# A change to a kernel

A Trainium2 kernel in Tile. Each change is traced through the code before it is run; then its result is given, and at the end why.

## The inputs

From the reference program:

~~~python
kernel_name = 'mk_flamingo_gated_d1_seqx_r4_957b65'
~~~

The reference program's inputs, by name, type and shape:

~~~text
x: float32 [4, 512, 512]
ctx_2048: float32 [4, 1601, 512]
g_xattn: float32 [1]
g_ffn: float32 [1]
L0_xattn_q_w: float32 [512, 512]
L0_xattn_q_b: float32 [512]
L0_xattn_k_w: float32 [512, 512]
L0_xattn_k_b: float32 [512]
L0_xattn_v_w: float32 [512, 512]
L0_xattn_v_b: float32 [512]
L0_xattn_k_img_w: float32 [512, 512]
L0_xattn_k_img_b: float32 [512]
L0_xattn_v_img_w: float32 [512, 512]
L0_xattn_v_img_b: float32 [512]
L0_xattn_o_w: float32 [512, 512]
L0_xattn_o_b: float32 [512]
L0_xattn_norm_q_w: float32 [512]
L0_xattn_norm_k_w: float32 [512]
L0_xattn_norm_k_img_w: float32 [512]
L0_ffn_w_gate: float32 [512, 8]
L0_ffn_w_gate_up: float32 [8, 512, 512]
L0_ffn_w_down: float32 [8, 256, 512]
L0_ffn_w_sh_gate_up: float32 [512, 2048]
L0_ffn_w_sh_down: float32 [1024, 512]
~~~

## The kernel

This version passes the check below. Parts that the changes do not touch are left out, as marked.

~~~python
import math
from contextlib import ExitStack
import concourse.bass as bass
import concourse.tile as tile
from concourse import mybir
from concourse.masks import make_identity
from concourse._compat import with_exitstack
F32 = mybir.dt.float32
FPR = mybir.dt.float32r
BF16 = mybir.dt.bfloat16
I32 = mybir.dt.int32
AF = mybir.ActivationFunctionType
ALU = mybir.AluOpType
AX = mybir.AxisListType
PSUM = bass.MemoryType.PSUM
DRAM = bass.MemoryType.DRAM
P = 128
B, L, D = 4, 512, 512
T = B * L
NH, HD = 16, 32
NTXT, NIMG = 1344, 257
NK = NTXT + NIMG
NCC = D // P
NG = 4
# ... lines 25 to 40 stand in the diff
def flamingo_block(ctx: ExitStack, tc: tile.TileContext, a: dict, out: bass.AP, dbg=None):
    nc = tc.nc
    const = ctx.enter_context(tc.tile_pool(name="const", bufs=1))
    dram = ctx.enter_context(tc.tile_pool(name="dram", bufs=1, space=DRAM))
    idf = const.tile([P, P], F32, name="idf")
    make_identity(nc, idf)
    idr = const.tile([P, P], FPR, name="idr")
# ... lines 48 to 57 stand in the diff
        return t
    def split_weight(pool, stage, ap, name, tag=None, cols=D):
        n = ap.shape[1]
        h = pool.tile([P, n, cols], FPR, name=name + "h", tag=(tag or name) + "h")
        l = pool.tile([P, n, cols], FPR, name=name + "l", tag=(tag or name) + "l")
        for c in range(n):
            raw = stage.tile([P, cols], F32, name=f"{name}raw{c}", tag="wraw")
            nc.sync.dma_start(raw, ap[:, c, :])
# ... lines 66 to 122 stand in the diff
        l = wp.tile([P, NCC, P], FPR, name=f"cl{name}", tag="cl")
        nc.sync.dma_start(raw[:, :, :m], ap)
        nc.gpsimd.tensor_scalar(h[:, :, :m], raw[:, :, :m], 1.0, 0.0, ALU.mult, ALU.add)
        nc.vector.tensor_sub(l[:, :, :m], raw[:, :, :m], bc(h[:, :, :m]))
        return h, l
    def layernorm(wp, dst, src, name):
        st = wp.tile([P, 6], F32, name=f"bs{name}", tag="bs")
        mv = wp.tile([P, 2], F32, name=f"mv{name}", tag="mv")
        nc.vector.bn_stats(st, src)
# ... lines 132 to 348 stand in the diff
    NF = FS // P
    Xn = dram.tile([T, D], F32, name="Xn")
    Acc = dram.tile([T, D], F32, name="Acc")
    Xs = dram.tile([NB * P, D], F32, name="Xs")
    Ys = dram.tile([NB * P, D], F32, name="Ys")
    rt = ctx.enter_context(tc.tile_pool(name="rt", bufs=1))
    logits = rt.tile([P, NT, NE], F32, name="logits")
    def tanh_gate(ap, name):
        g = rt.tile([P, 1], F32, name=name)
        nc.gpsimd.dma_start(g, ap.partition_broadcast(P))
        nc.scalar.activation(g, g, AF.Tanh)
        return g
    gx = tanh_gate(a["gx"], "gx")
    gf = tanh_gate(a["gf"], "gf")
    with ExitStack() as s:
        w2 = s.enter_context(tc.tile_pool(name="w2", bufs=1))
        wp = s.enter_context(tc.tile_pool(name="wp2", bufs=2))
        stg = s.enter_context(tc.tile_pool(name="stg2", bufs=2))
        cp = s.enter_context(tc.tile_pool(name="cp", bufs=1))
        cp2 = s.enter_context(tc.tile_pool(name="cp2", bufs=2))
        psp = s.enter_context(tc.tile_pool(name="ps2", bufs=8, space=PSUM))
        zero = w2.tile([P, D], F32, name="zero")
        nc.gpsimd.memset(zero, 0.0)
        for i in range(NB):
            nc.gpsimd.dma_start(Xs[i * P:(i + 1) * P, :], zero)
        Wo = split_weight(w2, stg, a["wo"], "wo")
        Wg = split_weight(w2, stg, a["wg"], "wg", cols=NE)
        Wgu = (w2.tile([P, NCC, 2 * FS], FPR, name="wguh"), w2.tile([P, NCC, 2 * FS], FPR, name="wgul"))
        for j in range(4):
            for c in range(NCC):
                raw = stg.tile([P, D], F32, name=f"wgur{j}_{c}", tag="wraw")
                f = slice(j * D, (j + 1) * D)
                nc.sync.dma_start(raw, a["wsgu"][:, c, f])
                nc.gpsimd.tensor_scalar(Wgu[0][:, c, f], raw, 1.0, 0.0, ALU.mult, ALU.add)
                nc.vector.tensor_sub(Wgu[1][:, c, f], raw, bc(Wgu[0][:, c, f]))
        Wd = split_weight(w2, stg, a["wsd"], "wsd")
        bo = bcast_row(w2, a["bo"], "bo")
        for ch in range(NT // CH):
            xh = cp2.tile([P, NCC, CH * P], FPR, name=f"xh{ch}", tag="xh")
            xl = cp2.tile([P, NCC, CH * P], FPR, name=f"xl{ch}", tag="xl")
            x2 = []
            for k in range(CH):
                t = ch * CH + k
                b, q0 = t // 4, (t % 4) * P
                h, l = load_split(wp, Ad[b].rearrange("(c p) q -> p c q", p=P)[:, :, q0:q0 + P], P, f"o{t}")
                po = psp.tile([P, D], F32, name=f"po{t}", tag="ps")
                mm3(po, h, l, Wo[0], Wo[1], P)
                xt = wp.tile([P, D], F32, name=f"x2i{t}", tag="x2i")
                nc.sync.dma_start(xt, a["x"][t * P:(t + 1) * P, :])
                ob = wp.tile([P, D], F32, name=f"ob{t}", tag="ob")
                nc.vector.tensor_add(ob, po, bo)
                xr = cp2.tile([P, D], F32, name=f"x2{t}", tag=f"x2_{k}")
                nc.vector.scalar_tensor_tensor(xr, ob, gx, xt, ALU.mult, ALU.add)
                x2.append(xr)
                xn = wp.tile([P, D], F32, name=f"xn2{t}", tag="xn2")
                layernorm(wp, xn, xr, f"m{t}")
                nc.sync.dma_start(Xn[t * P:(t + 1) * P, :], xn)
                pt = psp.tile([P, NCC, P], F32, name=f"mt{t}", tag="ps")
                for c in range(NCC):
                    nc.tensor.transpose(pt[:, c, :], xn[:, c * P:(c + 1) * P], idf)
                f = slice(k * P, (k + 1) * P)
                nc.scalar.copy(xh[:, :, f], pt)
                nc.vector.tensor_sub(xl[:, :, f], pt, bc(xh[:, :, f]))
            pl = psp.tile([NE, CH * P], F32, name=f"pl{ch}", tag="ps")
            for c in range(NCC):
                nc.tensor.matmul(pl, Wg[0][:, c, :], xh[:, c, :], start=(c == 0), stop=False)
                nc.tensor.matmul(pl, Wg[1][:, c, :], xh[:, c, :], start=False, stop=False)
                nc.tensor.matmul(pl, Wg[0][:, c, :], xl[:, c, :], start=False, stop=(c == NCC - 1))
            ls = wp.tile([NE, CH * P], F32, name=f"ls{ch}", tag="ls")
            nc.vector.tensor_copy(ls, pl)
            pl2 = psp.tile([P, CH, NE], F32, name=f"plt{ch}", tag="ps")
            for k in range(CH):
                nc.tensor.transpose(pl2[:, k, :], ls[:, k * P:(k + 1) * P], idf[:NE, :NE])
            nc.vector.tensor_copy(logits[:, ch * CH:(ch + 1) * CH, :], pl2)
            ah = cp.tile([P, NF, CH * P], FPR, name=f"ah{ch}", tag="ah")
            al = cp.tile([P, NF, CH * P], FPR, name=f"al{ch}", tag="al")
            for j in range(NF):
                pp2 = []
                for u in range(2):
                    pg = psp.tile([P, CH * P], F32, name=f"pg{ch}_{j}_{u}", tag="ps")
                    f = slice(u * FS + j * P, u * FS + (j + 1) * P)
                    for c in range(NCC):
                        nc.tensor.matmul(pg, Wgu[0][:, c, f], xh[:, c, :], start=(c == 0), stop=False)
                        nc.tensor.matmul(pg, Wgu[1][:, c, f], xh[:, c, :], start=False, stop=False)
                        nc.tensor.matmul(pg, Wgu[0][:, c, f], xl[:, c, :], start=False, stop=(c == NCC - 1))
                    pp2.append(pg)
                sg = wp.tile([P, CH * P], F32, name=f"sg{ch}_{j}", tag="sg")
                nc.scalar.activation(sg, pp2[0], AF.Silu)
                ac = wp.tile([P, CH * P], F32, name=f"ac{ch}_{j}", tag="ac")
                nc.vector.tensor_mul(ac, sg, pp2[1])
                nc.gpsimd.tensor_scalar(ah[:, j, :], ac, 1.0, 0.0, ALU.mult, ALU.add)
                nc.vector.tensor_sub(al[:, j, :], ac, bc(ah[:, j, :]))
            for k in range(CH):
                t = ch * CH + k
                py = psp.tile([P, D], F32, name=f"py{t}", tag="ps")
                mm3(py, ah[:, :, k * P:(k + 1) * P], al[:, :, k * P:(k + 1) * P], Wd[0], Wd[1], P, n=NF)
                acc = wp.tile([P, D], F32, name=f"acc{t}", tag="acc")
                nc.vector.scalar_tensor_tensor(acc, py, gf, x2[k], ALU.mult, ALU.add)
                nc.sync.dma_start(Acc[t * P:(t + 1) * P, :], acc)
    with ExitStack() as s:
        w3 = s.enter_context(tc.tile_pool(name="w3", bufs=1))
        rp = s.enter_context(tc.tile_pool(name="rp", bufs=1))
        bp = s.enter_context(tc.tile_pool(name="bp", bufs=3))
        psp = s.enter_context(tc.tile_pool(name="ps3", bufs=2, space=PSUM))
        We = w3.tile([P, NE, 6, D], F32, name="we")
        for e in range(NE):
            nc.sync.dma_start(We[:, e, 0:NCC, :], a["wgu"][e])
            nc.sync.dma_start(We[:, e, NCC:, :], a["wd"][e])
# ... lines 457 to 463 left out
        nc.vector.tensor_sub(ex, top, top[:, :, 0:1].broadcast_to(shp))
        nc.scalar.activation(ex, ex, AF.Exp)
        z = rp.tile([P, NT], F32, name="z")
        nc.vector.tensor_reduce(z, ex, AX.X, ALU.add)
        nc.vector.reciprocal(z, z)
        nc.vector.tensor_mul(ex, ex, z.unsqueeze(2).broadcast_to(shp))
# ... lines 470 to 472 left out
        nc.vector.tensor_scalar(z2, z2, gf, None, ALU.mult)
        wt = rp.tile([P, NT, 2], F32, name="wt")
        nc.vector.tensor_mul(wt, ex[:, :, 0:2], z2.unsqueeze(2).broadcast_to([P, NT, 2]))
        lane = rp.tile([P, NE], F32, name="lane")
        nc.gpsimd.iota(lane, pattern=[[1, NE]], base=0, channel_multiplier=0, allow_small_or_imprecise_dtypes=True)
# ... lines 478 to 480 left out
        lane_b = lane.unsqueeze(1).broadcast_to(shp)
        for k in range(2):
            nc.vector.tensor_tensor(hot[k], lane_b, idxf[:, :, k:k + 1].broadcast_to(shp), ALU.is_equal)
        mask = rp.tile(shp, F32, name="mask")
        nc.vector.tensor_add(mask, hot[0], hot[1])
        ones = rp.tile([P, P], F32, name="ones")
        nc.gpsimd.memset(ones, 1.0)
        before = rp.tile([P, P], F32, name="before")
        nc.gpsimd.affine_select(before, ones, pattern=[[1, P]], compare_op=ALU.is_gt, fill=0.0, base=0, channel_multiplier=-1)
        pr = psp.tile([P, NT, NE], F32, name="pr", tag="px")
        nc.tensor.matmul(pr, before, mask, start=True, stop=True)
        pn = psp.tile([P, NT, NE], F32, name="pn", tag="px")
        nc.tensor.matmul(pn, ones, mask, start=True, stop=True)
# ... lines 494 to 526 left out
        for t in range(NT):
            xn = bp.tile([P, D], F32, name=f"xs{t}", tag="xs")
# ... lines 529 to 532 left out
        for i in range(NB):
            xb = bp.tile([P, D], F32, name=f"xb{i}", tag="xb")
            nc.sync.dma_start(xb, Xs[i * P:(i + 1) * P, :])
            pt = psp.tile([P, NCC, P], F32, name=f"bt{i}", tag="pt")
            for c in range(NCC):
                nc.tensor.transpose(pt[:, c, :], xb[:, c * P:(c + 1) * P], idf)
            xt = bp.tile([P, NCC, P], F32, name=f"xbt{i}", tag="xbt")
# ... lines 540 to 549 left out
            pa = psp.tile([P, 2, P], F32, name=f"bat{i}", tag="pt")
            for c in range(2):
                nc.tensor.transpose(pa[:, c, :], ac[:, c * P:(c + 1) * P], idf)
            at = bp.tile([P, 2, P], F32, name=f"bact{i}", tag="bact")
# ... lines 554 to 560 left out
        for t in range(NT):
            acc = bp.tile([P, D], F32, name=f"fa{t}", tag="fa")
            nc.sync.dma_start(acc, Acc[t * P:(t + 1) * P, :])
            for k in range(2):
# ... lines 565 to 569 left out
                acc = r
            nc.sync.dma_start(out[t * P:(t + 1) * P, :], acc)
_W = dict(wq="q_w", wk="k_w", wv="v_w", wki="k_img_w", wvi="v_img_w", wo="o_w")
_V = dict(bq="q_b", bk="k_b", bv="v_b", bki="k_img_b", bvi="v_img_b", bo="o_b",
          nq="norm_q_w", nk="norm_k_w", nki="norm_k_img_w")
# ... lines 575 to 585 left out
    a["ctx_txt"] = tiles(ctx[:, NIMG:].reshape(B * NTXT, D))
    a["ctx_img"] = tiles(ctx[:, :2 * P].reshape(B * 2 * P, D))
# ... lines 588 to 615 left out
~~~

## The check

Each version is built for the chip and then run in the instruction-level simulator with its race detector on. The run must end, and the outputs must be finite and agree with the reference within bounds. A version can fail by a data race, a semaphore race, a deadlock, NaN or inf, wrong values, a read of memory that it has not written, or a refusal by the build. The simulator fills memory that was never written with NaN and refuses most reads of bytes that still belong to an earlier tile. Tile gives a tile its slot at its first write; tiles of one tag take their slots in the order in which the code first writes them, while other ready work may be reordered; a deadlock over slots is found when the kernel is built. The race detector takes semaphore waits and drains, with what follows from them, as order. Queue order serves between TensorE's matmuls and transposes, except in the row-tile case below; on another engine it does not order a compute instruction's write after an earlier compute instruction's read, whatever the distance. It also counts as data races, when nothing orders them, two engines on one PSUM bank and 32-partition quadrant, reads included; two matmuls from different row tiles of one tiling mode into one bank and quadrant; and two Pool instructions in which different Q7 cores both read or both write the same 16 partitions, the cores being counted from each operand's start partition. A wait on an engine's compute instruction covers its earlier compute instructions. Most reads of SBUF or PSUM bytes last written under another tensor's name are refused, padding included.

## Change 1, to the kernel above

~~~diff
--- before.py
+++ after.py
@@ -25,16 +25,18 @@
 NE, FI, FS = 8, 256, 1024
 QEPS, LEPS = 1e-6, 1e-5
 HALF = 336
+CUTS = [11, 15, 18, 21, 24, 27, 30, 32, 35, 38, 40, 42] + [42] * 5
+NP = [2] * 16
+P_BUFS = 12
 KT = [(i * P, min(P, NK - i * P)) for i in range((NK + P - 1) // P)]
 def bc(ap):
     return ap.bitcast(F32)
 def merge(*streams):
-    live = [[iter(g), n, 0] for g, n in streams if n > 0]
+    live = [[iter(g), n, 0.0, lo, hi] for g, n, lo, hi in streams if n > 0]
     while live:
-        s = min(live, key=lambda e: (e[2] + 1) / e[1])
+        s = min(live, key=lambda e: e[3] + (e[4] - e[3]) * e[2] / e[1])
         try:
-            next(s[0])
-            s[2] += 1
+            s[2] += next(s[0])
         except StopIteration:
             live.remove(s)
 @with_exitstack
@@ -48,10 +50,423 @@
     nc.vector.tensor_copy(idr, idf)
     mhalf = const.tile([P, 1], F32, name="mhalf")
     nc.gpsimd.memset(mhalf, -0.5)
+    ones = const.tile([P, HD], F32, name="ones")
+    nc.gpsimd.memset(ones, 1.0)
     Kd = [dram.tile([2, D, NK], F32, name=f"Kd{b}") for b in range(B)]
     Vd = [dram.tile([NK, D], F32, name=f"Vd{b}") for b in range(B)]
     Qd = [dram.tile([2, D, L], F32, name=f"Qd{b}") for b in range(B)]
     Ad = [dram.tile([D, L], F32, name=f"Ad{b}") for b in range(B)]
+    def split(h, l, src, heng=None, leng=None):
+        nc.gpsimd.tensor_scalar(h, src, 1.0, 0.0, ALU.mult, ALU.add)
+        (leng or nc.vector).tensor_sub(l, src, bc(h))
+    def mm3(ps, xh, xl, w, m, n=NCC, step=3):
+        for c in range(n):
+            wh, wl = w[c]
+            nc.tensor.matmul(ps, xh[:, c, :m], wh, start=(c == 0), stop=False)
+            nc.tensor.matmul(ps, xh[:, c, :m], wl, start=False, stop=False)
+            nc.tensor.matmul(ps, xl[:, c, :m], wh, start=False, stop=(c == n - 1))
+            yield 648.0
+    def run(g):
+        for _ in g:
+            pass
+    with ExitStack() as s:
+        sb = s.enter_context(tc.tile_pool(name="sb", bufs=1))
+        ps = s.enter_context(tc.tile_pool(name="ps", bufs=1, space=PSUM))
+        BUFS = dict(cr=2, ch=2, cl=2, kf=2, kn=2, kh=2, kl=2, vf=2, sq=1, p=P_BUFS, qst=2, vg=2, cs=1, jk=2,
+                    st=2, s=3, av=1, m=2, at=2, fin=3, x=2)
+        def tl(pool, shape, dt, name, tag):
+            return pool.tile(shape, dt, name=name, tag=tag, bufs=BUFS.get(tag, 2))
+        def row(dst, ap):
+            nc.gpsimd.dma_start(dst, ap.partition_broadcast(P))
+        def load_weight(ap, name, place):
+            w = []
+            for c in range(NCC):
+                raw = tl(sb, [P, D], F32, f"{name}r{c}", "cr")
+                nc.sync.dma_start(raw, ap[:, c, :])
+                h, l = place(c)
+                split(h, l, raw)
+                w.append((h, l))
+            return w
+        NKS = 8
+        vec = sb.tile([P, 3, D], F32, name="vec", tag="vec")
+        bk, bv, nk = (vec[:, i, :] for i in range(3))
+        def in_slots(name, tags):
+            ts = [tl(sb, [P, 4, D], FPR, f"{name}{i}", t) for i, t in enumerate(tags)]
+            return lambda c: (ts[0][:, c, :], ts[1][:, c, :])
+        kslot = {}
+        def in_kst(base):
+            def place(c):
+                r = []
+                for j in range(2):
+                    n = base + 2 * c + j
+                    if n // 3 not in kslot:
+                        kslot[n // 3] = tl(sb, [P, 3, D], FPR, f"wi{n // 3}", f"K{n // 3}")
+                    r.append(kslot[n // 3][:, n % 3, :])
+                return r
+            return place
+        def in_p(name):
+            def place(c):
+                return [tl(sb, [P, D], FPR, f"{name}{c}_{j}", "p") for j in range(2)]
+            return place
+        for t in [f"K{i}" for i in range(NKS)] + ["W0", "W1", "W2", "W3", "vec", "veca", "vecq"]:
+            BUFS[t] = 1
+        def kv_load(ap, m, name):
+            raw = tl(sb, [P, NCC, P], F32, f"cr{name}", "cr")
+            h = tl(sb, [P, NCC, P], FPR, f"ch{name}", "ch")
+            l = tl(sb, [P, NCC, P], FPR, f"cl{name}", "cl")
+            nc.sync.dma_start(raw[:, :, :m], ap)
+            split(h[:, :, :m], l[:, :, :m], raw[:, :, :m])
+            return h, l
+        def proj_norm(xhl, m, W, bias, name, ptag):
+            pk = tl(ps, [P, D], F32, f"pk{name}", ptag)
+            yield from mm3(pk[:m], *xhl, W, m)
+            kf = tl(sb, [P, D], F32, f"kf{name}", "kf")
+            nc.vector.tensor_add(kf[:m], pk[:m], bias[:m])
+            yield 50.0
+            sq = tl(sb, [P, D], BF16, f"sq{name}", "sq")
+            ss = tl(sb, [P, 3], F32, f"ss{name}", "ss")
+            nc.scalar.activation(sq[:m], kf[:m], AF.Square, accum_out=ss[:m, 0:1])
+            yield 50.0
+            nc.gpsimd.tensor_scalar(ss[:m, 1:2], ss[:m, 0:1], 1.0 / D, QEPS, ALU.mult, ALU.add)
+            nc.gpsimd.tensor_tensor(ss[:m, 2:3], ss[:m, 1:2], mhalf[:m], ALU.pow)
+            return kf, ss
+        def norm_store(kf, ss, m, wnorm, dests, name, ptag):
+            kn = tl(sb, [P, D], F32, f"kn{name}", "kn")
+            nc.vector.scalar_tensor_tensor(kn[:m], kf[:m], ss[:m, 2:3], wnorm[:m], ALU.mult, ALU.mult)
+            yield 50.0
+            pt = tl(ps, [P, NCC, P], F32, f"pt{name}", ptag)
+            for c in range(NCC):
+                nc.tensor.transpose(pt[:, c, :m], kn[:m, c * P:(c + 1) * P], idf[:m, :m])
+            kh = tl(sb, [P, NCC, P], FPR, f"kh{name}", "kh")
+            kl = tl(sb, [P, NCC, P], FPR, f"kl{name}", "kl")
+            nc.scalar.copy(kh[:, :, :m], pt[:, :, :m])
+            yield 430.0
+            nc.vector.tensor_sub(kl[:, :, :m], pt[:, :, :m], bc(kh[:, :, :m]))
+            for dst, d0, s0, n in dests:
+                for i, src in ((0, kh), (1, kl)):
+                    nc.sync.dma_start(
+                        dst[i].rearrange("(c p) k -> p c k", p=P)[:, :, d0:d0 + n],
+                        bc(src[:, :, s0:s0 + n]))
+            yield 50.0
+        def v_project(xhl, m, W, bias, dests, name, ptag):
+            pv = tl(ps, [P, D], F32, f"pv{name}", ptag)
+            yield from mm3(pv[:m], *xhl, W, m)
+            vf = tl(sb, [P, D], F32, f"vf{name}", "vf")
+            nc.vector.tensor_add(vf[:m], pv[:m], bias[:m])
+            for dst, d0, s0, n in dests:
+                nc.sync.dma_start(dst[d0:d0 + n, :], vf[s0:s0 + n, :])
+            yield 50.0
+        def layernorm(dst, src, name):
+            st = tl(sb, [P, 6], F32, f"bs{name}", "bs")
+            mv = tl(sb, [P, 4], F32, f"mv{name}", "mv")
+            nc.vector.bn_stats(st, src)
+            nc.vector.bn_aggr(mv[:, 0:2], st)
+            yield 50.0
+            nc.gpsimd.tensor_scalar(mv[:, 2:3], mv[:, 1:2], 1.0, LEPS, ALU.mult, ALU.add)
+            nc.gpsimd.tensor_tensor(mv[:, 3:4], mv[:, 2:3], mhalf, ALU.pow)
+            yield 50.0
+            nc.vector.tensor_scalar(dst, src, mv[:, 0:1], mv[:, 3:4], ALU.subtract, ALU.mult)
+        class KV:
+            def __init__(self, ap, m, name, wk_, wv_, vecs, dk, dv, tags=("m", "m", "m")):
+                self.__dict__.update(ap=ap, m=m, name=name, wk=wk_, wv=wv_, vecs=vecs, dk=dk, dv=dv, tags=tags)
+            def prepare(self):
+                self.x = kv_load(self.ap, self.m, self.name)
+                yield 0.0
+            def multiply(self):
+                self.kf = yield from proj_norm(self.x, self.m, self.wk, self.vecs[0], "k" + self.name, self.tags[0])
+                yield from v_project(self.x, self.m, self.wv, self.vecs[1], self.dv, "v" + self.name, self.tags[1])
+            def finish(self):
+                yield from norm_store(*self.kf, self.m, self.vecs[2], self.dk, "k" + self.name, self.tags[2])
+        class Q:
+            def __init__(self, t, w, vecs, tags):
+                self.__dict__.update(t=t, w=w, vecs=vecs, tags=tags)
+            def prepare(self):
+                t = self.t
+                xt = tl(sb, [P, D], F32, f"x{t}", "x")
+                nc.sync.dma_start(xt, a["x"][t * P:(t + 1) * P, :])
+                xn = tl(sb, [P, D], F32, f"xn{t}", "at")
+                yield from layernorm(xn, xt, f"q{t}")
+                yield 50.0
+                pt = tl(ps, [P, NCC, P], F32, f"xt{t}", self.tags[3])
+                for c in range(NCC):
+                    nc.tensor.transpose(pt[:, c, :], xn[:, c * P:(c + 1) * P], idf)
+                h = tl(sb, [P, NCC, P], FPR, f"qh{t}", "ch")
+                l = tl(sb, [P, NCC, P], FPR, f"ql{t}", "cl")
+                nc.scalar.copy(h, pt)
+                yield 430.0
+                nc.vector.tensor_sub(l, pt, bc(h))
+                self.x = (h, l)
+            def multiply(self):
+                self.kf = yield from proj_norm(self.x, P, self.w, self.vecs[0], f"q{self.t}", self.tags[0])
+            def finish(self):
+                dq = [(Qd[self.t // 4], (self.t % 4) * P, 0, P)]
+                yield from norm_store(*self.kf, P, self.vecs[1], dq, f"q{self.t}", self.tags[2])
+        def txt_job(t, tags=("m", "m", "m")):
+            k0, k1 = t * P, (t + 1) * P
+            dk, dv = [], []
+            for b in range(B):
+                lo, hi = max(k0, b * NTXT), min(k1, (b + 1) * NTXT)
+                if lo < hi:
+                    dk.append((Kd[b], lo - b * NTXT, lo - k0, hi - lo))
+                    dv.append((Vd[b], lo - b * NTXT, lo - k0, hi - lo))
+            return KV(a["ctx_txt"][t], P, f"t{t}", Wk, Wv, (bk, bv, nk), dk, dv, tags)
+        Wki = load_weight(a["wki"], "wki", in_kst(0))
+        veca = tl(sb, [P, 3, D], F32, "veca", "veca")
+        for i, n in enumerate(("bki", "bvi", "nki")):
+            row(veca[:, i, :], a[n])
+        Wvi = load_weight(a["wvi"], "wvi", in_kst(8))
+        Wq = load_weight(a["wq"], "wq", in_p("wq"))
+        vecq = tl(sb, [P, 2, D], F32, "vecq", "vecq")
+        row(vecq[:, 0, :], a["bq"])
+        row(vecq[:, 1, :], a["nq"])
+        nc.vector.tensor_scalar(vecq[:, 1, :], vecq[:, 1, :], 1.0 / math.sqrt(HD), None, ALU.mult)
+        Wk = load_weight(a["wk"], "wk", in_slots("wk", ("W0", "W1")))
+        Wv = load_weight(a["wv"], "wv", in_slots("wv", ("W2", "W3")))
+        for i, n in enumerate(("bk", "bv", "nk")):
+            row(vec[:, i, :], a[n])
+        tags = ("s", "st", "m", "av")
+        kvs = []
+        for t in range(9):
+            if t < 8:
+                m, ap = P, a["ctx_img"][t]
+                dk = [(Kd[t // 2], NTXT + (t % 2) * P, 0, P)]
+                dv = [(Vd[t // 2], NTXT + (t % 2) * P, 0, P)]
+            else:
+                m, ap = B, a["ctx_odd"]
+                dk = [(Kd[b], NK - 1, b, 1) for b in range(B)]
+                dv = [(Vd[b], NK - 1, b, 1) for b in range(B)]
+            kvs.append(KV(ap, m, f"i{t}", Wki, Wvi, [veca[:, i, :] for i in range(3)], dk, dv, tags))
+        kvs += [txt_job(t, tags) for t in range(CUTS[0])]
+        qs = [Q(t, Wq, [vecq[:, i, :] for i in range(2)], tags) for t in range(T // P)]
+        jobs = []
+        while kvs or qs:
+            if kvs:
+                jobs.append(kvs.pop(0))
+            if qs:
+                jobs.append(qs.pop(0))
+        n = len(jobs)
+        run(jobs[0].prepare())
+        for i in range(n + 1):
+            st = []
+            if i < n:
+                st.append((jobs[i].multiply(), 5300.0 if isinstance(jobs[i], KV) else 2700.0, 0.0, 1.0))
+            if i >= 1:
+                st.append((jobs[i - 1].finish(), 530.0, 0.7, 1.0))
+            if i + 1 < n:
+                st.append((jobs[i + 1].prepare(), 600.0, 0.0, 0.6))
+            merge(*st)
+        Kst = [tl(sb, [100, NK + 1], FPR, f"Kst{i}", f"K{i}") for i in range(NKS)]
+        one = [tl(sb, [2, NK], F32, f"one{i}", "vg") for i in range(2)]
+        for i, (lo, hi) in enumerate(((0, NTXT), (NTXT, NK))):
+            nc.gpsimd.memset(one[i], 0.0)
+            nc.gpsimd.memset(one[i][:, lo:hi], 1.0)
+        for k in Kst:
+            nc.vector.tensor_scalar(k[:, NK:], idf[:100, 0:1], 0.0, None, ALU.mult)
+            for i in range(2):
+                nc.sync.dma_start(bc(k[96 + 2 * i:98 + 2 * i, :NK]), one[i])
+        groups = {}
+        def load_group(i):
+            b, g = divmod(i, NG)
+            q = tl(sb, [100, NG, L], FPR, f"qst{i}", "qst")
+            for r, hl in ((0, 0), (1, 0), (2, 1)):
+                nc.sync.dma_start(
+                    bc(q[32 * r:32 * r + 32]),
+                    Qd[b][hl, g * P:(g + 1) * P, :].rearrange("(h d) q -> d h q", d=HD))
+            ks = []
+            for h in range(NG):
+                k = Kst[(i * NG + h) % NKS]
+                r0 = g * P + h * HD
+                for r, hl in ((0, 0), (1, 1), (2, 0)):
+                    nc.sync.dma_start(bc(k[32 * r:32 * r + 32, :NK]), Kd[b][hl, r0:r0 + HD, :])
+                ks.append(k)
+            v = tl(sb, [P, len(KT), P], F32, f"vg{i}", "vg")
+            nf = NK // P
+            nc.sync.dma_start(v[:, :nf, :], Vd[b][:nf * P, g * P:(g + 1) * P].rearrange("(t p) d -> p t d", p=P))
+            nc.sync.dma_start(v[:NK - nf * P, nf, :], Vd[b][nf * P:, g * P:(g + 1) * P])
+            groups[i] = (q, ks, v)
+        CHK = [(0, 448), (448, 448), (896, 448), (NTXT, NIMG)]
+        def scores(i):
+            q, ks, v = groups[i]
+            ne = NG - NP[i]
+            nm = tl(sb, [P, NG, 4, 3], F32, f"nm{i}", "nm")
+            mx = tl(sb, [P, NG, 4, 2], F32, f"mx{i}", "mx")
+            dd = tl(sb, [P, NG, 4, 3], F32, f"dd{i}", "dd")
+            ds = tl(sb, [P, NG, 4, 2], F32, f"ds{i}", "ds")
+            cc = tl(sb, [P, 4, NG, 2, 2], FPR, f"cc{i}", "cc")
+            pend = []
+            def shift(h0, h1):
+                if h0 >= h1:
+                    return
+                hs = slice(h0, h1)
+                nc.vector.tensor_reduce(mx[:, hs, :, 0], nm[:, hs], AX.X, ALU.min)
+                src = mx
+                if h1 <= ne:
+                    t = tl(sb, [P, NG, 4, 3], F32, f"tt{i}_{h0}", "tt")
+                    nc.vector.tensor_sub(t[:, hs], mx[:, hs, :, 0:1].broadcast_to([P, h1 - h0, 4, 3]), nm[:, hs])
+                    yield 100.0
+                    nc.scalar.activation(t[:, hs], t[:, hs], AF.Exp)
+                    yield 100.0
+                    nc.vector.tensor_mul(t[:, hs], t[:, hs], dd[:, hs])
+                    nc.vector.tensor_reduce(ds[:, hs, :, 0], t[:, hs], AX.X, ALU.add)
+                    yield 100.0
+                    nc.scalar.activation(ds[:, hs], ds[:, hs], AF.Ln)
+                    yield 100.0
+                    nc.vector.tensor_sub(ds[:, hs], mx[:, hs], ds[:, hs])
+                    src = ds
+                d4 = src[:, hs].rearrange("p h t k -> p t h k")
+                nc.vector.tensor_copy(cc[:, :, hs, :, 0], d4)
+                nc.vector.tensor_sub(cc[:, :, hs, :, 1], d4, bc(cc[:, :, hs, :, 0]))
+            for h in range(NG):
+                for t in range(4):
+                    lhsT = q[0:96, h, t * P:(t + 1) * P]
+                    for c, (k0, n) in enumerate(CHK):
+                        pt = tl(ps, [P, 512], F32, f"s{i}_{h}_{t}_{c}", "s")
+                        w = n + (n & 1)
+                        nc.tensor.matmul(pt[:, :w], lhsT, ks[h][0:96, k0:k0 + w], start=True, stop=True)
+                        m_out = nm[:, h, t, c:c + 1] if c < 3 else mx[:, h, t, 1:2]
+                        nc.vector.tensor_reduce(m_out, pt[:, :n], AX.X, ALU.max, negate=True)
+                        while pend:
+                            pend.pop()()
+                        if h < ne:
+                            def f(pt=pt, n=n, m_out=m_out, d_out=dd[:, h, t, c:c + 1] if c < 3 else ds[:, h, t, 1:2],
+                                  nm_=f"j{i}_{h}_{t}_{c}"):
+                                jk = tl(sb, [P, 448], BF16, nm_, "jk")
+                                nc.scalar.activation(jk[:, :n], pt[:, :n], AF.Exp, bias=m_out, accum_out=d_out)
+                            pend.append(f)
+                        yield w / 2.37
+                if h == ne - 1:
+                    while pend:
+                        pend.pop()()
+                    yield 50.0
+                    yield from shift(0, ne)
+            yield 50.0
+            yield from shift(ne, NG)
+            yield 200.0
+            pc = tl(ps, [16, L], FPR, f"pc{i}", "m")
+            for t in range(4):
+                nc.tensor.transpose(pc[:, t * P:(t + 1) * P], cc[:, t].rearrange("p h k s -> p (h k s)"), idr)
+            cs = tl(sb, [16, L], FPR, f"cs{i}", "cs")
+            nc.vector.tensor_copy(cs, bc(pc))
+            for h in range(NG):
+                nc.sync.dma_start(bc(q[96:100, h, :]), bc(cs[4 * h:4 * h + 4, :]))
+            yield 230.0
+        NF_ = NTXT // P
+        ORDER = list(range(NF_ + 1, len(KT))) + [NF_] + list(range(NF_))
+        MID = NTXT - NF_ * P
+        def attend(i):
+            b, g = divmod(i, NG)
+            q, ks, v = groups.pop(i)
+            ne = NG - NP[i]
+            pheads = range(ne, NG)
+            av = tl(ps, [P, L], F32, f"av{i}", "av")
+            acc_i, acc_t = {}, {}
+            yi = tl(sb, [P, L], F32, f"yi{i}", "fin") if ne < NG else None
+            state = dict(started=set())
+            def mm(h, kt, p, r0, r1, stop):
+                k = (h, "t" if (h >= ne and r0 < MID and kt == NF_) or kt < NF_ else "i") if h >= ne else (h, "")
+                nc.tensor.matmul(av[HD * h:HD * h + HD], v[r0:r1, kt, HD * h:HD * h + HD], p[r0:r1],
+                                 start=k not in state["started"], stop=stop)
+                state["started"].add(k)
+            def weigh(kt, kw, pt):
+                for h in range(NG):
+                    if h < ne:
+                        mm(h, kt, pt[h], 0, kw, kt == ORDER[-1])
+                    elif kt == NF_:
+                        mm(h, kt, pt[h], MID, P, True)
+                        state["mid"] = pt
+                    else:
+                        if kt == 0:
+                            mm(h, NF_, state["mid"][h], 0, MID, False)
+                        mm(h, kt, pt[h], 0, kw, kt == ORDER[-1])
+                for h in pheads:
+                    if kt == ORDER[0]:
+                        acc_i[h] = pt[h]
+                    elif kt > NF_:
+                        nc.gpsimd.tensor_add(acc_i[h][:kw], acc_i[h][:kw], pt[h][:kw])
+                    elif kt == NF_:
+                        nc.gpsimd.tensor_add(acc_i[h][MID:], acc_i[h][MID:], pt[h][MID:])
+                    elif kt == 0:
+                        acc_t[h] = pt[h]
+                        nc.gpsimd.tensor_add(acc_t[h][:MID], acc_t[h][:MID], state["mid"][h][:MID])
+                    else:
+                        nc.gpsimd.tensor_add(acc_t[h], acc_t[h], pt[h])
+                if kt == NF_ and ne < NG:
+                    nc.vector.tensor_copy(yi[HD * ne:], av[HD * ne:])
+            prev = None
+            exps = []
+            for kt in ORDER:
+                k0, kw = KT[kt]
+                pt = []
+                for h in range(NG):
+                    st = tl(ps, [P, L], F32, f"st{i}_{kt}_{h}", "st")
+                    nc.tensor.matmul(st[:kw], ks[h][0:100, k0:k0 + kw], q[0:100, h, :], start=True, stop=True)
+                    p = tl(sb, [P, L], F32, f"p{i}_{kt}_{h}", "p")
+                    while exps:
+                        exps.pop()()
+                    exps.append(lambda p=p, st=st, kw=kw: nc.scalar.activation(p[:kw], st[:kw], AF.Exp))
+                    pt.append(p)
+                    yield 216.0
+                if prev:
+                    weigh(*prev)
+                    yield 940.0
+                prev = (kt, kw, pt)
+            exps.pop()()
+            yield 100.0
+            weigh(*prev)
+            at = tl(sb, [P, L], F32, f"at{i}", "at")
+            nc.vector.tensor_copy(at, av)
+            yield 940.0
+            post.append(finish(i, at, yi, acc_i, acc_t, ne))
+        def finish(i, at, yi, acc_i, acc_t, ne):
+            b, g = divmod(i, NG)
+            if ne < NG:
+                r0 = HD * ne
+                z = [tl(ps, [P, L], F32, f"z{i}_{k}", "m") for k in range(2)]
+                for h in range(ne, NG):
+                    for k, acc in enumerate((acc_t, acc_i)):
+                        nc.tensor.matmul(z[k][HD * h:HD * h + HD], ones, acc[h], start=True, stop=True)
+                yield 940.0
+                rs = []
+                for k in range(2):
+                    r = tl(sb, [P, L], F32, f"rz{i}_{k}", "fin")
+                    nc.scalar.activation(r[r0:], z[k][r0:], AF.Ln)
+                    rs.append(r)
+                for r in rs:
+                    nc.scalar.activation(r[r0:], r[r0:], AF.Exp, scale=-1.0)
+                yield 300.0
+                nc.vector.tensor_mul(at[r0:], at[r0:], rs[0][r0:])
+                nc.vector.tensor_mul(yi[r0:], yi[r0:], rs[1][r0:])
+                nc.vector.tensor_add(at[r0:], at[r0:], yi[r0:])
+            nc.sync.dma_start(Ad[b][g * P:(g + 1) * P, :], at)
+            yield 50.0
+        def chain(*gs):
+            for g in gs:
+                yield from g
+        def jobs_stream(js):
+            for j in js:
+                yield from j.prepare()
+                yield from j.multiply()
+                yield from j.finish()
+        post = []
+        load_group(0)
+        run(scores(0))
+        n = B * NG
+        for i in range(n):
+            ATT = 13 * (4 * 216 + 940) + 100.0
+            streams = [(attend(i), ATT, 0.0, 1.0)]
+            if i + 1 < n:
+                load_group(i + 1)
+                streams.append((scores(i + 1), 16 * (3 * 189 + 109) + 1000.0, 0.08, 0.9))
+            if post:
+                streams.append((post.pop(), 1290.0, 0.02, 0.25))
+            js = [txt_job(t) for t in range(CUTS[i], CUTS[i + 1])]
+            if js:
+                streams.append((jobs_stream(js), 5950.0 * len(js), 0.0, 1.0))
+            merge(*streams)
+        run(post.pop())
+    if dbg is not None:
+        for b in range(B):
+            nc.sync.dma_start(dbg[b], Ad[b])
     def bcast_row(pool, ap, name, tag=None):
         t = pool.tile([P, ap.shape[-1]], F32, name=name, tag=tag or name)
         nc.gpsimd.dma_start(t, ap.partition_broadcast(P))
@@ -66,57 +481,12 @@
             nc.gpsimd.tensor_scalar(h[:, c, :], raw, 1.0, 0.0, ALU.mult, ALU.add)
             nc.vector.tensor_sub(l[:, c, :], raw, bc(h[:, c, :]))
         return h, l
-    def mm3(ps, xh, xl, wh, wl, m, n=NCC):
-        for c in range(n):
-            nc.tensor.matmul(ps, xh[:, c, :m], wh[:, c, :], start=(c == 0), stop=False)
-            nc.tensor.matmul(ps, xh[:, c, :m], wl[:, c, :], start=False, stop=False)
-            nc.tensor.matmul(ps, xl[:, c, :m], wh[:, c, :], start=False, stop=(c == n - 1))
     def rsqrt_small(pool, v, scale, eps, name):
         t = pool.tile([P, 1], F32, name=name + "t", tag="rs_t")
         r = pool.tile([P, 1], F32, name=name, tag="rs_r")
         nc.gpsimd.tensor_scalar(t, v, scale, eps, ALU.mult, ALU.add)
         nc.gpsimd.tensor_tensor(r, t, mhalf, ALU.pow)
         return r
-    def norm_project(wp, psp, trp, xh, xl, m, W, bias, wnorm, dests, name):
-        pk = psp.tile([P, D], F32, name=f"pk{name}", tag="proj")
-        mm3(pk[:m], xh, xl, W[0], W[1], m)
-        yield
-        kf = wp.tile([P, D], F32, name=f"kf{name}", tag="kf")
-        nc.vector.tensor_add(kf[:m], pk[:m], bias[:m])
-        sq = wp.tile([P, D], BF16, name=f"sq{name}", tag="sq")
-        ss = wp.tile([P, 1], F32, name=f"ss{name}", tag="ss")
-        nc.scalar.activation(sq[:m], kf[:m], AF.Square, accum_out=ss[:m])
-        r = rsqrt_small(wp, ss[:m], 1.0 / D, QEPS, f"r{name}") if m == P else None
-        if r is None:
-            t = wp.tile([P, 1], F32, name=f"rt{name}", tag="rs_t")
-            r = wp.tile([P, 1], F32, name=f"r{name}", tag="rs_r")
-            nc.gpsimd.tensor_scalar(t[:m], ss[:m], 1.0 / D, QEPS, ALU.mult, ALU.add)
-            nc.gpsimd.tensor_tensor(r[:m], t[:m], mhalf[:m], ALU.pow)
-        kn = wp.tile([P, D], F32, name=f"kn{name}", tag="kn")
-        nc.vector.scalar_tensor_tensor(kn[:m], kf[:m], r[:m], wnorm[:m], ALU.mult, ALU.mult)
-        yield
-        pt = trp.tile([P, NCC, P], F32, name=f"pt{name}", tag="proj")
-        for c in range(NCC):
-            nc.tensor.transpose(pt[:, c, :m], kn[:m, c * P:(c + 1) * P], idf[:m, :m])
-        kh = wp.tile([P, NCC, P], FPR, name=f"kh{name}", tag="kh")
-        kl = wp.tile([P, NCC, P], FPR, name=f"kl{name}", tag="kl")
-        nc.scalar.copy(kh[:, :, :m], pt[:, :, :m])
-        nc.vector.tensor_sub(kl[:, :, :m], pt[:, :, :m], bc(kh[:, :, :m]))
-        for dst, d0, s0, n in dests:
-            for i, src in ((0, kh), (1, kl)):
-                nc.sync.dma_start(
-                    dst[i].rearrange("(c p) k -> p c k", p=P)[:, :, d0:d0 + n],
-                    bc(src[:, :, s0:s0 + n]),
-                )
-        yield
-    def v_project(wp, psp, xh, xl, m, W, bias, dests, name):
-        pv = psp.tile([P, D], F32, name=f"pv{name}", tag="proj")
-        mm3(pv[:m], xh, xl, W[0], W[1], m)
-        vf = wp.tile([P, D], F32, name=f"vf{name}", tag="vf")
-        nc.vector.tensor_add(vf[:m], pv[:m], bias[:m])
-        for dst, d0, s0, n in dests:
-            nc.sync.dma_start(dst[d0:d0 + n, :], vf[s0:s0 + n, :])
-        yield
     def load_split(wp, ap, m, name):
         raw = wp.tile([P, NCC, P], F32, name=f"cr{name}", tag="cr")
         h = wp.tile([P, NCC, P], FPR, name=f"ch{name}", tag="ch")
@@ -132,217 +502,11 @@
         nc.vector.bn_aggr(mv, st)
         r = rsqrt_small(wp, mv[:, 1:2], 1.0, LEPS, f"lr{name}")
         nc.vector.tensor_scalar(dst, src, mv[:, 0:1], r, ALU.subtract, ALU.mult)
-    def transpose_split(wp, psp, src, name, hdst=None, ldst=None):
-        pt = psp.tile([P, NCC, P], F32, name=f"xt{name}", tag="proj")
-        for c in range(NCC):
-            nc.tensor.transpose(pt[:, c, :], src[:, c * P:(c + 1) * P], idf)
-        if hdst is None:
-            hdst = wp.tile([P, NCC, P], FPR, name=f"xh{name}", tag="xh")
-            ldst = wp.tile([P, NCC, P], FPR, name=f"xl{name}", tag="xl")
-        nc.scalar.copy(hdst, pt)
-        nc.vector.tensor_sub(ldst, pt, bc(hdst))
-        return hdst, ldst
-    with ExitStack() as s:
-        w0 = s.enter_context(tc.tile_pool(name="w0", bufs=1))
-        stg = s.enter_context(tc.tile_pool(name="stg", bufs=3))
-        wp = s.enter_context(tc.tile_pool(name="wp0", bufs=3))
-        psp = s.enter_context(tc.tile_pool(name="ps0", bufs=5, space=PSUM))
-        trp = s.enter_context(tc.tile_pool(name="ps0t", bufs=3, space=PSUM))
-        Wki = split_weight(w0, stg, a["wki"], "wki")
-        Wvi = split_weight(w0, stg, a["wvi"], "wvi")
-        Wq = split_weight(w0, stg, a["wq"], "wq")
-        bki = bcast_row(w0, a["bki"], "bki")
-        bvi = bcast_row(w0, a["bvi"], "bvi")
-        nki = bcast_row(w0, a["nki"], "nki")
-        bq = bcast_row(w0, a["bq"], "bq")
-        nq0 = bcast_row(w0, a["nq"], "nq0")
-        nq = w0.tile([P, D], F32, name="nq")
-        nc.vector.tensor_scalar(nq, nq0, 1.0 / math.sqrt(HD), None, ALU.mult)
-        for t in range(9):
-            if t < 8:
-                m, ap = P, a["ctx_img"][t]
-                dk = [(Kd[t // 2], NTXT + (t % 2) * P, 0, P)]
-                dv = [(Vd[t // 2], NTXT + (t % 2) * P, 0, P)]
-            else:
-                m, ap = B, a["ctx_odd"]
-                dk = [(Kd[b], NK - 1, b, 1) for b in range(B)]
-                dv = [(Vd[b], NK - 1, b, 1) for b in range(B)]
-            h, l = load_split(wp, ap, m, f"i{t}")
-            for _ in norm_project(wp, psp, trp, h, l, m, Wki, bki, nki, dk, f"ik{t}"):
-                pass
-            for _ in v_project(wp, psp, h, l, m, Wvi, bvi, dv, f"iv{t}"):
-                pass
-        for t in range(T // P):
-            xt = wp.tile([P, D], F32, name=f"x{t}", tag="x")
-            nc.sync.dma_start(xt, a["x"][t * P:(t + 1) * P, :])
-            xn = wp.tile([P, D], F32, name=f"xn{t}", tag="xn")
-            layernorm(wp, xn, xt, f"q{t}")
-            h, l = transpose_split(wp, trp, xn, f"q{t}")
-            dq = [(Qd[t // 4], (t % 4) * P, 0, P)]
-            for _ in norm_project(wp, psp, trp, h, l, P, Wq, bq, nq, dq, f"q{t}"):
-                pass
-    with ExitStack() as s:
-        kp = s.enter_context(tc.tile_pool(name="kp", bufs=1))
-        NKS = 9
-        Kst = [kp.tile([100, NK + 1], FPR, name=f"Kst{i}") for i in range(NKS)]
-        with tc.tile_pool(name="onep", bufs=1) as onep:
-            one = onep.tile([2, 2, NK], F32, name="one")
-            nc.vector.memset(one, 0.0)
-            nc.vector.memset(one[:, 0, :NTXT], 1.0)
-            nc.vector.memset(one[:, 1, NTXT:], 1.0)
-            for k in Kst:
-                nc.vector.tensor_scalar(k[:, NK:], idf[:100, 0:1], 0.0, None, ALU.mult)
-                nc.sync.dma_start(bc(k[96:98, :NK]), one[:, 0, :])
-                nc.sync.dma_start(bc(k[98:100, :NK]), one[:, 1, :])
-        w1 = s.enter_context(tc.tile_pool(name="w1", bufs=1))
-        stg = s.enter_context(tc.tile_pool(name="stg1", bufs=2))
-        wp = s.enter_context(tc.tile_pool(name="wp1", bufs=2))
-        gp = s.enter_context(tc.tile_pool(name="gp", bufs=2))
-        pp = s.enter_context(tc.tile_pool(name="pp", bufs=9))
-        sp = s.enter_context(tc.tile_pool(name="sp", bufs=2))
-        ps_s = s.enter_context(tc.tile_pool(name="ps_s", bufs=2, space=PSUM))
-        ps_t = s.enter_context(tc.tile_pool(name="ps_t", bufs=2, space=PSUM))
-        ps_a = s.enter_context(tc.tile_pool(name="ps_a", bufs=1, space=PSUM))
-        ps_m = s.enter_context(tc.tile_pool(name="ps_m", bufs=1, space=PSUM))
-        Wk = split_weight(w1, stg, a["wk"], "wk")
-        Wv = split_weight(w1, stg, a["wv"], "wv")
-        bk = bcast_row(w1, a["bk"], "bk")
-        bv = bcast_row(w1, a["bv"], "bv")
-        nk = bcast_row(w1, a["nk"], "nk")
-        def txt_tiles(t0, t1):
-            for t in range(t0, t1):
-                h, l = load_split(wp, a["ctx_txt"][t], P, f"t{t}")
-                k0, k1 = t * P, (t + 1) * P
-                dk, dv = [], []
-                for b in range(B):
-                    lo, hi = max(k0, b * NTXT), min(k1, (b + 1) * NTXT)
-                    if lo < hi:
-                        dk.append((Kd[b], lo - b * NTXT, lo - k0, hi - lo))
-                        dv.append((Vd[b], lo - b * NTXT, lo - k0, hi - lo))
-                yield from norm_project(wp, ps_m, ps_m, h, l, P, Wk, bk, nk, dk, f"k{t}")
-                yield from v_project(wp, ps_m, h, l, P, Wv, bv, dv, f"v{t}")
-        groups = {}
-        def load_group(i):
-            b, g = divmod(i, NG)
-            q = gp.tile([100, NG, L], FPR, name=f"qst{i}", tag="qst")
-            for r, hl in ((0, 0), (1, 0), (2, 1)):
-                nc.sync.dma_start(
-                    bc(q[32 * r:32 * r + 32]),
-                    Qd[b][hl, g * P:(g + 1) * P, :].rearrange("(h d) q -> d h q", d=HD),
-                )
-            ks = []
-            for h in range(NG):
-                k = Kst[(i * NG + h) % NKS]
-                r0 = g * P + h * HD
-                for r, hl in ((0, 0), (1, 1), (2, 0)):
-                    nc.sync.dma_start(bc(k[32 * r:32 * r + 32, :NK]), Kd[b][hl, r0:r0 + HD, :])
-                ks.append(k)
-            v = gp.tile([P, len(KT), P], F32, name=f"vg{i}", tag="vg")
-            nf = NK // P
-            nc.sync.dma_start(
-                v[:, :nf, :],
-                Vd[b][:nf * P, g * P:(g + 1) * P].rearrange("(t p) d -> p t d", p=P),
-            )
-            nc.sync.dma_start(v[:NK - nf * P, nf, :], Vd[b][nf * P:, g * P:(g + 1) * P])
-            groups[i] = (q, ks, v)
-        def scores(i):
-            q, ks, v = groups[i]
-            nm = sp.tile([P, NG, 4, 3], F32, name=f"nm{i}", tag="nm")
-            mx = sp.tile([P, NG, 4, 2], F32, name=f"mx{i}", tag="mx")
-            dd = sp.tile([P, NG, 4, 3], F32, name=f"dd{i}", tag="dd")
-            ds = sp.tile([P, NG, 4, 2], F32, name=f"ds{i}", tag="ds")
-            for h in range(NG):
-                for t in range(4):
-                    lhsT = q[0:96, h, t * P:(t + 1) * P]
-                    for c in range(3):
-                        ps = ps_s.tile([P, 2, 512], F32, name=f"s{i}_{h}_{t}_{c}", tag="s")
-                        jk = sp.tile([P, 2, HALF], BF16, name=f"j{i}_{h}_{t}_{c}", tag="jk")
-                        if c < 2:
-                            for j in range(2):
-                                k0 = (2 * c + j) * HALF
-                                nc.tensor.matmul(ps[:, j, :HALF], lhsT, ks[h][0:96, k0:k0 + HALF],
-                                                 start=True, stop=True)
-                            src, junk = ps[:, :, :HALF], jk
-                            m_out, d_out = nm[:, h, t, c:c + 1], dd[:, h, t, c:c + 1]
-                            axis = AX.XY
-                        else:
-                            nc.tensor.matmul(ps[:, 0, :NIMG + 1], lhsT, ks[h][0:96, NTXT:NK + 1],
-                                             start=True, stop=True)
-                            src, junk = ps[:, 0, :NIMG], jk[:, 0, :NIMG]
-                            m_out, d_out = mx[:, h, t, 1:2], ds[:, h, t, 1:2]
-                            axis = AX.X
-                        nc.vector.tensor_reduce(m_out, src, axis, ALU.max, negate=True)
-                        nc.scalar.activation(junk, src, AF.Exp, bias=m_out, accum_out=d_out)
-                    yield
-            tt = sp.tile([P, NG, 4, 2], F32, name=f"tt{i}", tag="tt")
-            nc.vector.tensor_tensor(mx[:, :, :, 0], nm[:, :, :, 0], nm[:, :, :, 1], ALU.min)
-            nc.vector.tensor_sub(tt, mx[:, :, :, 0:1].broadcast_to([P, NG, 4, 2]), nm[:, :, :, 0:2])
-            nc.scalar.activation(tt, tt, AF.Exp)
-            nc.vector.tensor_mul(tt, tt, dd[:, :, :, 0:2])
-            nc.vector.tensor_add(ds[:, :, :, 0], tt[:, :, :, 0], tt[:, :, :, 1])
-            nc.scalar.activation(ds, ds, AF.Ln)
-            nc.vector.tensor_sub(ds, mx, ds)
-            cc = sp.tile([P, 4, NG, 2, 2], FPR, name=f"cc{i}", tag="cc")
-            dst = ds.rearrange("p h t k -> p t h k")
-            nc.vector.tensor_copy(cc[:, :, :, :, 0], dst)
-            nc.vector.tensor_sub(cc[:, :, :, :, 1], dst, bc(cc[:, :, :, :, 0]))
-            pc = ps_m.tile([16, L], FPR, name=f"pc{i}", tag="proj")
-            for t in range(4):
-                nc.tensor.transpose(pc[:, t * P:(t + 1) * P],
-                                    cc[:, t].rearrange("p h k s -> p (h k s)"), idr)
-            cs = sp.tile([16, L], FPR, name=f"cs{i}", tag="cs")
-            nc.vector.tensor_copy(cs, bc(pc))
-            for h in range(NG):
-                nc.scalar.dma_start(bc(q[96:100, h, :]), bc(cs[4 * h:4 * h + 4, :]))
-            yield
-        def attend(i):
-            b, g = divmod(i, NG)
-            q, ks, v = groups.pop(i)
-            av = ps_a.tile([P, L], F32, name=f"av{i}", tag="av")
-            pend = None
-            def weigh(kt, kw, ps):
-                for h in range(NG):
-                    nc.tensor.matmul(av[HD * h:HD * h + HD], v[:kw, kt, HD * h:HD * h + HD], ps[h][:kw],
-                                     start=(kt == 0), stop=(kt == len(KT) - 1))
-            for kt, (k0, kw) in enumerate(KT):
-                pt = []
-                for h in range(NG):
-                    st = ps_t.tile([P, L], F32, name=f"st{i}_{kt}_{h}", tag="st")
-                    nc.tensor.matmul(st[:kw], ks[h][0:100, k0:k0 + kw], q[0:100, h, :], start=True, stop=True)
-                    p = pp.tile([P, L], F32, name=f"p{i}_{kt}_{h}", tag="p")
-                    nc.scalar.activation(p[:kw], st[:kw], AF.Exp)
-                    pt.append(p)
-                    yield
-                if pend:
-                    weigh(*pend)
-                pend = (kt, kw, pt)
-            weigh(*pend)
-            at = gp.tile([P, L], F32, name=f"at{i}", tag="at")
-            nc.vector.tensor_copy(at, av)
-            nc.sync.dma_start(Ad[b][g * P:(g + 1) * P, :], at)
-            yield
-        last = [11, 21, 32, 42]
-        for _ in txt_tiles(0, last[0]):
-            pass
-        load_group(0)
-        for _ in scores(0):
-            pass
-        n = B * NG
-        for i in range(n):
-            streams = [(attend(i), 53)]
-            if i + 1 < n:
-                load_group(i + 1)
-                streams.append((scores(i + 1), 17))
-            b, g = divmod(i, NG)
-            if b + 1 < B:
-                lo, hi = last[b], last[b + 1]
-                cuts = [lo + (hi - lo) * j // (NG - 1) for j in range(NG)] + [hi]
-                if g < NG - 1:
-                    streams.append((txt_tiles(cuts[g], cuts[g + 1]), 4 * (cuts[g + 1] - cuts[g])))
-            merge(*streams)
-    if dbg is not None:
-        for b in range(B):
-            nc.sync.dma_start(dbg[b], Ad[b])
+    def mm3(ps, xh, xl, wh, wl, m, n=NCC):
+        for c in range(n):
+            nc.tensor.matmul(ps, xh[:, c, :m], wh[:, c, :], start=(c == 0), stop=False)
+            nc.tensor.matmul(ps, xh[:, c, :m], wl[:, c, :], start=False, stop=False)
+            nc.tensor.matmul(ps, xl[:, c, :m], wh[:, c, :], start=False, stop=(c == n - 1))
     NT = T // P
     NB = 2 * T // P + NE - 1
     CH = 2
~~~

### Trace

1. Hunks in order.
- Constants: `CUTS`, `NP = [2] * 16`, `P_BUFS = 12`; `merge` now orders streams by yielded cost.
- Large insertion: const tile `ones`; one SBUF pool `sb` and one PSUM pool `ps` with per-tag `BUFS`; image weights placed in tags `K0..K5`, `Wq` in tag `p`; prologue jobs; `Kst` (8 tiles); new `scores`, `attend` (Pool accumulators `acc_i`, `acc_t` held in `p` tiles), `finish` deferred through `post`.
- Removal of the old `mm3`, `norm_project`, `v_project`.
- Removal of the old prologue and attention; old `mm3` defined again for the later phases.

2. PSUM. Tags in `ps`: `s` 3, `st` 2, `av` 1, `m` 2. Each tile is one bank, 8 banks in total. It fits exactly.

3. SBUF per partition, bytes. `cr`, `ch`, `cl`, `kf`, `kn`, `kh`, `kl`, `vf`, `at`, `x`: 10 × 4096 = 40960. `sq` 1024. `p` 12 × 2048 = 24576. `qst` 2 × 8192 = 16384. `vg` 2 × 6656 = 13312. `cs` 2048. `jk` 1792. `fin` 6144. `K0..K7`: 1602 × 4 = 6408, about 6432 padded, × 8 = 51456. `W0..W3` 32768. `vec`, `veca` 12288, `vecq` 4096. Sum 206848. Small tags (`ss`, `bs`, `mv`, `nm`, `mx`, `dd`, `ds`, `cc`, `tt`) add about 2 × (32+32+32+192+128+192+128+256+192) = 2368. `const` adds 512+512+32+128 = 1184. Total about 210400 against about 212992 usable. It fits with roughly 2.5 KiB left, subject to padding.

4. Weight placement. `in_kst(0)` uses n = 0..7 and `in_kst(8)` n = 8..15, so `kslot` keys run 0..5, with `K2` shared by both weights at different columns. The last readers are the nine image jobs in the prologue, traced before `Kst` is first written, so those slots are released. `Wq` takes 8 of the 12 `p` slots and is last read by the Q jobs, before any `attend`. No cycle here.

5. Text tile availability. Batch 0 needs text rows 0..1343, tiles 0..10, covered by `CUTS[0] = 11`. `load_group(4)` is called at i = 3, after iterations 0..2 have traced tiles up to `CUTS[3] = 21`; batch 1 ends at row 2688 = 21 × 128. `load_group(8)` at i = 7 needs 31.5 tiles, `CUTS[7] = 32`. `load_group(12)` at i = 11 needs 42, `CUTS[11] = 42`. The list has 17 entries, and i + 1 reaches 16. The reads are covered.

6. `p` slots inside `attend(0)`. `ne = 2`, `NF_ = 10`, `ORDER = [11, 12, 10, 0, ..., 9]`, `MID = 64`. `weigh(prev)` is traced after the next trip's tiles, except that the last Exp of that trip is pending in `exps`.
- kt = 11: four tiles; h2 and h3 become `acc_i`, held until `finish`.
- kt = 0 trip: live are 2 `acc_i`, 4 of kt 10, 4 of kt 0, which makes 10.
- kt = 1 trip: 2 `acc_i`, 2 `state["mid"]`, 4 of kt 0, and 3 of kt 1 written before `weigh(0)`: 11, at most 12.
- Later trips: 4 accumulators, 4 previous, 4 current: 12, with the twelfth written after `weigh(prev)` is traced.
Within one group the count stays at 12 or below.

7. `p` slots across groups. Can `attend(1)` starve while `finish(0)` still holds 4 accumulators? `finish` runs as stream `(post.pop(), 1290.0, 0.02, 0.25)`. `attend` starts at key 0 and each 216 adds 216/23552 = 0.009; after three yields the key is 0.0275, above 0.02, so the `z` matmuls, last readers of `acc_t` and `acc_i`, are traced after three score matmuls. At that point 4 + 2 or 3 slots are live. The tiles are written in code order and take free slots, so the four are released early. This closes.

8. Tag `m` (2 banks) at i = 1, where `finish(0)`, `jobs_stream` and later `scores(2)` share it. The job stream has n = 5950 × 3 = 17850 (tiles 15..17). Order of tracing: `attend` first step (key 0, first in the list), then the job at key 0: `prepare` yields 0.0, then `proj_norm` writes `pk` (tag `m`) with c = 0 and yields 648, key 0.036. `attend` advances to 0.0275. `finish` at 0.02 runs: `z[0]` is first written by the h = 2, k = 0 matmul, `z[1]` by the next one.

9. Live `m` tiles at that point: `pk`, `z[0]`, `z[1]`, three for two slots. `z[1]` must wait for a release. `z[0]` is released only after `nc.scalar.activation(r[r0:], z[k][r0:], AF.Ln)`, which follows the h = 3 matmul into `z[0]`. `pk` is released after its c = 1..3 matmuls and `tensor_add(kf[:m], pk[:m], bias[:m])`. These are traced after the `z` matmuls but do not depend on them: they need only `ch`, `cl`, `Wk`, `bk`. Other ready work may be reordered, so Tile can run either chain ahead of the waiting write. The first writes stay in code order `pk`, `z[0]`, `z[1]`. No slot cycle is forced; the next `m` tile `pv` waits for `z[0]` or `z[1]`, whose Ln reads need `fin` slots.

10. Tag `fin` (3 slots). `yi(0)` and two `rz` make three. `yi(1)` is first written at `weigh(10)`, in the kt = 0 trip after about 3 × 1804 − 940 + 864 + 940, key above 0.2; `finish` keys are 0.02, 0.188, 0.241, so the final `tensor_add(at[r0:], ...)` is due at 0.241. In `attend`, trips cost 864, 1804, 1804, then 864 before `weigh(10)`: 5336/23552 = 0.227. So `yi(1)` is traced before the multiplications and the final `tensor_add` that release `rz` and `yi(0)`. Those instructions do not depend on `yi(1)` and can move ahead; the restart matmuls on `av` wait meanwhile. No forced cycle.

11. `av` accumulation for h = 2, 3. Image group: kt 11 `start=True`, kt 12, then `mm(h, 10, pt, MID, P, True)` on rows 64..127. Copy to `yi[64:]`. Text group restarts with `mm(h, NF_, mid, 0, MID, False)` under the new key `(h, "t")`, clearing only that head's quadrant. The bits are right.

12. Row tiles. At `weigh(10)`, `v[64:128]` and `p[64:128]` form a 64-row tile at row 64, writing `av[64:96]`. At `weigh(0)`, `v[0:64]` forms a 64-row tile at row 0 into the same bank and quadrant. The Trainium skill, page PSUM — Partial Sum Buffer, states that different row tiles must not write one bank together. Between them stands `nc.vector.tensor_copy(yi[HD * ne:], av[HD * ne:])`: it waits for the row-64 matmuls, and the row-0 matmuls wait for its read. In the next group the order is carried by `tensor_copy(at, av)` and the slot release. That closes the pair. The copy reads quadrants 2 and 3 only.

13. Pool adds. `acc_i[h][MID:] += pt[h][MID:]` has all operands starting at 64; the previous Pool add wrote `acc_i[h][:65]` counted from 0, so partition 64 changes core, but this is a read after write that Tile gives a semaphore. `mid[h][:MID]` is read by Pool from 0 and `mid[h][MID:]` from 64, disjoint partitions. kt 12 has `kw = 65`, all reads limited to `:kw`.

14. Values. For h ≥ ne, `mx[..., 0]` is the minimum of negated maxima and `mx[..., 1]` the negated image maximum; `finish` divides by the column sums through Ln and Exp. For h < ne the log-sum shift matches the old code with three chunks. `dd`, `ds`, `tt` are read only on `0:ne`, where written. Column NK of `Kst` is zeroed before the 258-wide matmul.

15. Weighing. No certain fault emerged. The riskiest access is the row-0 restart into `av[64:128]`, closed by the `yi` copy. The remaining risks are scheduler deadlock on `m` or `fin`, and the narrow SBUF margin. A pass is expected.

Verdict before the run: it passes the check (chance of passing: 57 in 100).

### Result

The version passed the check.

## Why change 1 passed

A near version produced NaN or inf:

~~~text
NonfiniteError: Kd1_72 has 12288 nan elements, 23.985009369144286%
~~~

From that version to this one:

~~~diff
--- before.py
+++ after.py
@@ -26,5 +26,5 @@
 QEPS, LEPS = 1e-6, 1e-5
 HALF = 336
-LAST = [11, 21, 32, 42]
+CUTS = [11, 15, 18, 21, 24, 27, 30, 32, 35, 38, 40, 42] + [42] * 5
 NP = [2] * 16
 P_BUFS = 12
@@ -237,5 +237,5 @@
                 dv = [(Vd[b], NK - 1, b, 1) for b in range(B)]
             kvs.append(KV(ap, m, f"i{t}", Wki, Wvi, [veca[:, i, :] for i in range(3)], dk, dv, tags))
-        kvs += [txt_job(t, tags) for t in range(LAST[0])]
+        kvs += [txt_job(t, tags) for t in range(CUTS[0])]
         qs = [Q(t, Wq, [vecq[:, i, :] for i in range(2)], tags) for t in range(T // P)]
         jobs = []
@@ -460,11 +460,7 @@
             if post:
                 streams.append((post.pop(), 1290.0, 0.02, 0.25))
-            b, g = divmod(i, NG)
-            if b + 1 < B:
-                lo, hi = LAST[b], LAST[b + 1]
-                cuts = [lo + (hi - lo) * j // NG for j in range(NG + 1)]
-                js = [txt_job(t) for t in range(cuts[g], cuts[g + 1])]
-                if js:
-                    streams.append((jobs_stream(js), 5950.0 * len(js), 0.0, 0.92 if g == NG - 1 else 1.0))
+            js = [txt_job(t) for t in range(CUTS[i], CUTS[i + 1])]
+            if js:
+                streams.append((jobs_stream(js), 5950.0 * len(js), 0.0, 1.0))
             merge(*streams)
         run(post.pop())
~~~

The tightest place is the order between the text jobs that write `Kd[b]` and `Vd[b]` and the `load_group(i + 1)` that reads them. The rule comes from the code: a read waits only on writes traced before it, and `load_group(i + 1)` is called before that trip's `merge(*streams)`. All text tiles of a batch must therefore be traced in earlier trips.

`CUTS` meets this with no spare tile:
- `load_group(4)` at i = 3 needs 2688 / 128 = 21 tiles, and `CUTS[3]` is 21.
- i = 7 needs 31.5 tiles and has 32.
- i = 11 needs 42 and has 42.

The near version used `lo + (hi - lo) * j // NG`, which gives 11, 13, 16, 18, 21 for b = 0. Tiles 18 to 20 fell in trip 3, after `load_group(4)`. They hold columns 960 to 1343 of `Kd[1]`, 384 columns. One slice `Kd[b][hl, r0:r0 + HD, :]` has 32 rows, so 32 × 384 = 12288 elements were unwritten, and 384 / 1601 = 23.985%. Both figures match the message on `Kd1_72`, and that DMA into `Kst` is the only read of `Kd` in the printed code. The kernel before the change was protected by its divisor, `// (NG - 1)`, which puts all text tiles of the next batch into the trips before g = 3. On a chip the early load would likely fetch stale bytes (not run).

The trace in hindsight. Step 5 decided it: its counts 21, 31.5 and 42 against `CUTS` recount correctly and cover the read that broke the near version. Step 15 ranked the `av` restart as riskiest and did not name this zero-slack order. Step 10 first gives "3 × 1804 − 940 + 864 + 940", which is 6276; the cost before `weigh(10)` is 5336, the value that the step then uses. Steps 9 and 10 rested on Tile moving ready work ahead of a write that waits for an `m` or `fin` slot, and step 3 on assumed padding. The successful build settles both doubts: no slot deadlock, and SBUF fits.

To carry over. When a change moves producer jobs between trips of a loop that prefetches from a DRAM tile, count by hand which rows are traced before each prefetch call. Jobs merged in the same trip, after the call, do not count.
